# A change to a kernel

A Trainium2 kernel in raw Bass. Each change is traced through the code before it is run; then its result is given, and at the end why.

## The inputs

From the reference program:

~~~python
kernel_name = 'mk_seq_postln_d1_jaxref_r8_0f6d5a'
~~~

The reference program's inputs, by name, type and shape:

~~~text
L0_attn_x: float32 [2, 1024, 512]
L0_attn_Wq: float32 [512, 512]
L0_attn_Wk: float32 [512, 128]
L0_attn_Wv: float32 [512, 128]
L0_attn_Wo: float32 [512, 512]
L0_ffn_gate_w: float32 [16, 512]
L0_ffn_w_gate_up: float32 [16, 256, 512]
L0_ffn_w_down: float32 [16, 512, 128]
L0_ffn_shared_w_gate_up: float32 [1024, 512]
L0_ffn_shared_w_down: float32 [512, 512]
~~~

## The kernel

This version passes the check below. Parts that the changes do not touch are left out, as marked.

~~~python
from contextlib import ExitStack
import concourse.bass as bass
from concourse import mybir
F32 = mybir.dt.float32
F32R = mybir.dt.float32r
BF16 = mybir.dt.bfloat16
I32 = mybir.dt.int32
ALU = mybir.AluOpType
ACT = mybir.ActivationFunctionType
AX = mybir.AxisListType
P = 128
BATCH, SEQ, DIM = 2, 1024, 512
TOKENS = BATCH * SEQ
HEADS, KV_HEADS, HEAD = 32, 8, 16
REP = HEADS // KV_HEADS
PAIRS = HEAD // 2
KC = DIM // P
CHUNK = 512
CHUNKS = TOKENS // CHUNK
KT = SEQ // P
GROUPS = BATCH * KV_HEADS
SETS = HEADS * PAIRS // P
# ... lines 23 to 25 left out
VW = 32
EXPERTS, INTER = 16, 128
SHARED = 512 // INTER
SLOT_TILES = 2 * TOKENS // P + EXPERTS
SAFE_NORM = 160.0
LARGEST = 3.4028234663852886e38
DMA = 16
# ... lines 33 to 35 left out
def project_qkv(nc, x_t, w_qkv, cos, sin, ident_dram, q_s, k_s, m_s, values, ident, bound, loose):
    with ExitStack() as c:
        sb = lambda n, s, d=F32: c.enter_context(nc.sbuf_tensor(n, s, d))
        sem = lambda n: c.enter_context(nc.semaphore(n))
# ... lines 40 to 60 left out
        acc = [c.enter_context(nc.psum_tensor(f"acc{j}", [P, CHUNK], F32)) for j in range(COLS)]
        small = c.enter_context(nc.psum_tensor("small", [P, CHUNK], F32))
        w_in, x_in, table_in, ident_in = [sem(f"w_in{j}") for j in range(SETS + 2)], [sem("x_in0"), sem("x_in1")], sem("table_in"), sem("ident_in")
# ... lines 64 to 67 left out
        squared, summed, normed = sem("squared"), sem("summed"), sem("normed")
# ... lines 69 to 76 left out
        def _(sp):
# ... lines 78 to 93 left out
            with sp.Fori(0, CHUNKS) as n:
                col = n * CHUNK
                for s in range(N_SETS):
                    rows = P // 2 if s == 0 else P
# ... lines 98 to 113 left out
        def _(act):
# ... lines 115 to 126 left out
            with act.Fori(0, CHUNKS) as n:
                for s in range(N_SETS):
                    act.wait_ge(projected, n * COLS + 2 * s + 3)
                    act.wait_ge(summed, n * N_SETS + s + 1)
                    for half in range(2):
                        last = nc.scalar.activation(sq[:, half, :], acc[2 * s + half][:], ACT.Square)
# ... lines 133 to 204 left out
        def _(pool):
# ... lines 206 to 213 left out
            for n in range(1, CHUNKS):
# ... lines 215 to 217 left out
                nc.gpsimd.tensor_tensor(x_lo[:, :, cols], xs[n % 2][:], x_hi[:, :, cols], ALU.subtract).then_inc(x_split, 1)
        @block.tensor
        def _(pe):
# ... lines 221 to 223 left out
            with pe.Fori(0, CHUNKS) as n:
# ... lines 225 to 227 left out
                def norms(s):
                    pe.wait_ge(squared, n * N_SETS + s + 2)
                    if s == 0:
                        pe.wait_ge(normed, n + 1)
                    for half in range(2):
                        last = nc.tensor.matmul(small[32 * s:32 * s + 32, :], sum_heads[:], sq[:, half, :],
                                                start=half == 0, stop=half == 1)
                    last.then_inc(summed, 1)
                for j in range(COLS):
# ... lines 237 to 244 left out
                    for i, (k, a, b) in enumerate(terms):
                        last = nc.tensor.matmul(acc[j][:], a[:, k, j * P:(j + 1) * P], b[:, k, :],
                                                start=i == 0, stop=i == len(terms) - 1)
                    last.then_inc(projected, 1)
# ... lines 249 to 253 left out
            for n in range(CHUNKS):
                for t in range(CHUNK // P):
                    at = n * CHUNK + t * P
                    last = nc.tensor.transpose(acc[n][:, t * P:(t + 1) * P], v_t[:, at:at + P], ident[:])
                last.then_inc(v_turned, 1)
            pe.wait_ge(top_ready, 1)
            nc.tensor.transpose(small[0:1, 0:P], least_row[:], ident[:]).then_inc(top_turned, 1)
            pe.wait_ge(top_one, 2)
            nc.tensor.matmul(small[:, P:P + 1], ones_row[:], k_one[:], start=True, stop=True).then_inc(top_spread, 1)
def exact_maxima(nc, q_s, k_s, m_s, ident, bound, loose):
    with ExitStack() as c:
        sb = lambda n, s, d=F32: c.enter_context(nc.sbuf_tensor(f"em_{n}", s, d))
        sem = lambda n: c.enter_context(nc.semaphore(f"em_{n}"))
        q_st, k_st = sb("q_st", [4 * HEAD, SEQ], F32R), sb("k_st", [4 * HEAD, SEQ], F32R)
# ... lines 268 to 270 left out
        score_ps = c.enter_context(nc.psum_tensor("em_score_ps", [P, SEQ], F32))
        turn_ps = c.enter_context(nc.psum_tensor("em_turn_ps", [KT, P], F32))
# ... lines 273 to 281 left out
        def _(sp):
            def body():
                with sp.Fori(0, GROUPS) as g:
                    b, kv = g // KV_HEADS, g % KV_HEADS
# ... lines 286 to 313 left out
        def _(dve):
            def body():
# ... lines 316 to 318 left out
                with dve.Fori(0, GROUPS) as g:
                    for r in range(REP):
# ... lines 321 to 329 left out
                        nc.vector.tensor_scalar(minus[:], top[:], -1.0, None, ALU.mult).then_inc(negated, 1)
# ... lines 331 to 334 left out
                        nc.vector.tensor_tensor(m_lo[:], turn_ps[:], m_hi[:], ALU.subtract).then_inc(split, 1)
# ... lines 336 to 338 left out
        def _(pe):
            def body():
                prime(pe, scored)
                with pe.Fori(0, GROUPS) as g:
                    for r in range(REP):
# ... lines 344 to 346 left out
                        for qt in range(KT):
                            pe.wait_ge(topped, h * KT + qt + 1)
                            width = (qt + 1) * P
                            for a in range(0, width, CHUNK):
                                last = nc.tensor.matmul(score_ps[:, a:min(a + CHUNK, width)], q_st[:, qt * P:(qt + 1) * P],
                                                        k_st[:, a:min(a + CHUNK, width)], start=True, stop=True)
                            last.then_inc(scored, 1)
                        pe.wait_ge(negated, h + 1)
                        nc.tensor.transpose(turn_ps[:], minus[:], ident[:]).then_inc(turned, 1)
            where_loose(pe, body)
def attend(nc, q_s, k_s, m_s, values, bound, o_s, d_s):
    with ExitStack() as c:
        sb = lambda n, s, d=F32: c.enter_context(nc.sbuf_tensor(n, s, d))
        sem = lambda n: c.enter_context(nc.semaphore(n))
        ROWS = 4 * HEAD + 3
        SLOTS = 4
        q_st = [sb(f"q_st{p}", [P, REP, SEQ], F32R) for p in range(2)]
        k_st = [sb(f"k_st{p}", [P, SEQ], F32R) for p in range(2)]
        v_st = [sb(f"v_st{p}", [P, KT, VW]) for p in range(2)]
        prob = [sb(f"prob{j}", [P, REP, SEQ]) for j in range(SLOTS)]
        o_t = [sb(f"o_t{p}", [P, SEQ]) for p in range(2)]
        cap = sb("cap", [P, P])
        ring = [c.enter_context(nc.psum_tensor(f"ring{j}", [P, SEQ], F32)) for j in range(3)]
# ... lines 370 to 376 stand in the diff
        UNIT = []
        for kt in range(KT):
            width = SEQ - kt * P
            heads = 1 if width > CHUNK else 2 if width > CHUNK // 2 else REP
            UNIT += [(kt, h, heads) for h in range(0, REP, heads)]
# ... lines 382 to 404 left out
                if credit < cost / 2 and v < UNITS + AHEAD - 1:
                    break
                credit -= cost
                weigh_after[v].append(todo.pop(0))
        assert not todo
# ... lines 410 to 416 stand in the diff
                for r in range(2):
                    sp.dma_start(q[32 * r:32 * r + 32, :, :].bitcast(F32),
                                 q_s[bass.ds(head, REP), :, :, cols].rearrange("h a d t -> (a d) h t")).then_inc(st, DMA)
                    for s in range(2):
# ... lines 421 to 431 stand in the diff
                        g = b * KV_HEADS + i * 2 + parity
                        sp.wait_ge(scored, (g + 1) * UNITS)
                        nxt = i * 2 + 2 + parity
                        if b + 1 < BATCH:
                            load(parity, b + nxt // KV_HEADS, nxt % KV_HEADS)
                        else:
                            load(parity, b, nxt % KV_HEADS)
                        sp.wait_ge(out_copied, g + 2)
                        for h in range(REP):
                            head = (i * 2 + parity) * REP + h
                            sp.dma_start(o_s[bass.ds(head, 1), :, b * SEQ:(b + 1) * SEQ].rearrange("h d t -> (h d) t"),
                                         o_t[parity][32 * h:32 * h + HEAD, :]).then_inc(out_stored[parity], DMA)
                            sp.dma_start(d_s[bass.ds(head, 1), b * SEQ:(b + 1) * SEQ],
                                         o_t[parity][32 * h + HEAD:32 * h + HEAD + 1, :]).then_inc(out_stored[parity], DMA)
            for parity in range(2):
                sp.wait_ge(loaded[parity], (GROUPS // 2 + 1) * LOADS * DMA)
                sp.wait_ge(out_stored[parity], GROUPS // 2 * STORES * DMA + 1)
        @block.scalar
        def _(act):
            def exp_unit(g, u, first=False):
                kt, h, heads = UNIT[u]
                act.wait_ge(scored, g * UNITS + u + 1)
                if h == 0 and not (first and kt < SLOTS):
# ... lines 455 to 461 stand in the diff
                for u in range(UNITS):
                    exp_unit(g, u)
            for u in range(AHEAD):
                exp_unit(GROUPS, u)
        @block.gpsimd
        def _(pool):
# ... lines 468 to 473 stand in the diff
                                    pattern=[[1, P]], channel_multiplier=-1).then_inc(cap_made, 1)
            pool.wait_ge(cap_made, 2)
            pool.wait_ge(v_blank, 4)
            stage_v(0, 0, 0)
            with pool.Fori(0, GROUPS // 2) as i:
                for parity in range(2):
                    g = i * 2 + parity
# ... lines 481 to 483 left out
                    stage_v(1 - parity, nxt // KV_HEADS, nxt % KV_HEADS)
        @block.vector
        def _(dve):
            def mask_unit(g, u):
                kt, h, heads = UNIT[u]
                diag = prob[kt % SLOTS][:, h:h + heads, kt * P:(kt + 1) * P]
                dve.wait_ge(expd, g * UNITS + u + 1)
# ... lines 491 to 509 stand in the diff
            with dve.Fori(0, GROUPS // 2) as i:
                for parity in range(2):
                    g = i * 2 + parity
                    for u in range(AHEAD, UNITS + AHEAD):
                        if u == UNITS + AHEAD - 1:
                            dve.wait_ge(weighed, (g + 1) * KT + 1)
                            dve.wait_ge(out_stored[parity], i * (STORES * DMA) + 1)
                            nc.vector.tensor_copy(o_t[parity][:], out_ps[:]).then_inc(out_copied, 1)
                        mask_unit(g + u // UNITS, u % UNITS)
        @block.tensor
        def _(pe):
            def score(parity, u):
                kt, h0, heads = UNIT[u]
                view = unit_view(ring[u % 3], kt, heads)
                for h in range(heads):
                    for a, b, _ in halves(kt):
                        last = nc.tensor.matmul(view[:, h, a - kt * P:b - kt * P],
                                                k_st[parity][:, kt * P:(kt + 1) * P],
                                                q_st[parity][:, h0 + h, a:b], start=True, stop=True)
                last.then_inc(scored, 1)
            def weigh(parity, g, kt, half):
# ... lines 531 to 534 left out
                    pe.wait_ge(v_staged, g + 1)
                    pe.wait_ge(out_copied, g + 1)
                last_of_bank = (kt + 1) * P == HALF[bank][1]
                for h in range(REP):
                    last = nc.tensor.matmul(out_ps[32 * h:32 * h + VW, a:b], v_st[parity][:, kt, :],
                                            prob[kt % SLOTS][:, h, a:b], start=kt == 0, stop=last_of_bank)
# ... lines 541 to 548 stand in the diff
                    pe.wait_ge(expd, u - 2)
                score(0, u)
            with pe.Fori(0, GROUPS // 2) as i:
                for parity in range(2):
                    g = i * 2 + parity
                    for u in range(AHEAD, UNITS + AHEAD):
                        nxt, v = divmod(u, UNITS)
                        pe.wait_ge(expd, (g + nxt) * UNITS + LAST_IN_SLOT[v] + 1)
                        if u == UNITS:
                            pe.wait_ge(loaded[1 - parity], (i + 1 + parity) * (LOADS * DMA))
                        score(parity ^ nxt, v)
                        for kt, half in weigh_after[u]:
                            weigh(parity, g, kt, half)
def project_out(nc, x, w_o, w_gate, ident, o_s, d_s, r_s, x_s, rows, t_hi, t_lo, logits):
    with ExitStack() as c:
        sb = lambda n, s, d=F32: c.enter_context(nc.sbuf_tensor(f"po_{n}", s, d))
        sem = lambda n: c.enter_context(nc.semaphore(f"po_{n}"))
        ps = lambda n: c.enter_context(nc.psum_tensor(f"po_{n}", [P, CHUNK], F32))
        TILES = CHUNK // P
# ... lines 568 to 575 left out
        eps = sb("eps", [P, 1])
        stats = sb("stats", [P, TILES, 6])
        moments = sb("moments", [P, TILES, 2])
        spread = sb("spread", [P, TILES])
        scale = sb("scale", [P, TILES])
# ... lines 581 to 591 left out
        projected, added, counted, averaged, rooted, scaled, normed = [
            sem(n) for n in ("projected", "added", "counted", "averaged", "rooted", "scaled", "normed")]
# ... lines 594 to 598 left out
        def _(sp):
# ... lines 600 to 607 left out
            with sp.Fori(0, CHUNKS // 2) as i:
                for p in range(2):
# ... lines 610 to 612 left out
                    sp.dma_start(o_c[p][:], o_s.rearrange("(c h) d t -> (h d) c t", c=KC)[:, :, cols]).then_inc(o_in[p], DMA)
                    for k in range(KC):
                        heads = P // HEAD
                        sp.dma_start(r_c[p][:, k, :], r_s[k * heads:(k + 1) * heads, cols].unsqueeze(1).to_broadcast(
                            [heads, HEAD, CHUNK])).then_inc(r_in[p], DMA)
# ... lines 618 to 620 left out
            for n in range(CHUNKS):
                sp.wait_ge(rows_kept, (n + 1) * TILES + TILES)
                sp.dma_start(x_s[n * CHUNK:(n + 1) * CHUNK, :].rearrange("(t p) d -> p t d", p=P),
                             rows[:, n * TILES:(n + 1) * TILES, :]).then_inc(rows_out, DMA)
            sp.wait_ge(rows_out, CHUNKS * DMA)
        @block.gpsimd
        def _(pool):
            with pool.Fori(0, CHUNKS // 2) as i:
                for p in range(2):
                    n = i * 2 + p
                    pool.wait_ge(o_in[p], (i + 1) * DMA)
                    pool.wait_ge(r_in[p], (i + 1) * (KC * DMA))
                    pool.wait_ge(projected, n * TILES + 1)
                    nc.gpsimd.tensor_tensor(a_hi[p][:], o_c[p][:], r_c[p][:], ALU.mult).then_inc(a_high, 1)
                    pool.wait_ge(a_high, n + 1)
                    nc.gpsimd.tensor_tensor(o_c[p][:], o_c[p][:], r_c[p][:], ALU.mult).then_inc(divided, 1)
                    pool.wait_ge(divided, n + 1)
                    nc.gpsimd.tensor_tensor(a_lo[p][:], o_c[p][:], a_hi[p][:], ALU.subtract).then_inc(a_split, 1)
        @block.scalar
        def _(act):
# ... lines 641 to 647 left out
            with act.Fori(0, CHUNKS // 2) as i:
                for p in range(2):
                    n = i * 2 + p
                    for step in range(TILES + 2):
                        if step < TILES:
                            act.wait_ge(averaged, n * TILES + step + 1)
                            nc.scalar.activation(spread[:, step:step + 1], moments[:, step, 1:2], ACT.Sqrt,
                                                 bias=eps[:, 0:1]).then_inc(rooted, 1)
# ... lines 656 to 667 left out
        def _(dve):
# ... lines 669 to 671 left out
            nc.vector.reciprocal(den[:], den[:]).then_inc(inverted, 1)
            nc.vector.memset(eps[:], 1e-5).then_inc(eps_made, 1)
            dve.wait_ge(w_high, 1)
            nc.vector.tensor_tensor(wo_lo[:], wo[:], wo_hi[:], ALU.subtract).then_inc(w_split, 1)
            dve.wait_ge(w_high, 2)
            nc.vector.tensor_tensor(wg_lo[:], wg[:], wg_hi[:], ALU.subtract).then_inc(w_split, 1)
            with dve.Fori(0, CHUNKS // 2) as i:
                for p in range(2):
                    n = i * 2 + p
                    for step in range(TILES + 4):
                        if step < TILES:
# ... lines 683 to 688 left out
                            nc.vector.tensor_tensor(fresh[:, t, :], wo_ps[t % 2][:], row, ALU.add).then_inc(added, 1)
                            dve.wait_ge(added, n * TILES + t + 2 + TILES)
                            if t >= 1:
                                dve.wait_ge(counted, n * TILES + t)
                            nc.vector.bn_stats(stats[:, t, :], fresh[:, t, :]).then_inc(counted, 1)
                        if 2 <= step < TILES + 2:
                            t = step - 2
                            dve.wait_ge(rooted, n * TILES + t + 1)
                            if step == TILES:
                                dve.wait_ge(counted, n * TILES + TILES)
                            nc.vector.reciprocal(scale[:, t:t + 1], spread[:, t:t + 1]).then_inc(scaled, 1)
                        if 1 <= step <= TILES:
                            t = step - 1
                            nc.vector.bn_aggr(moments[:, t, :], stats[:, t, :]).then_inc(averaged, 1)
                        if 2 <= step < TILES + 2:
                            t = step - 2
                            dve.wait_ge(scaled, n * TILES + t + 1)
                            nc.vector.tensor_scalar(fresh[:, t, :], fresh[:, t, :], moments[:, t, 0:1], scale[:, t:t + 1],
                                                    ALU.subtract, ALU.mult).then_inc(normed, 1)
                        if step >= 4:
# ... lines 709 to 711 left out
                            nc.vector.tensor_tensor(t_lo[:, :, cols], turn_ps[t][:].rearrange("p (k t) -> p k t", k=KC),
                                                    t_hi[:, :, cols], ALU.subtract).then_inc(turned_low, 1)
# ... lines 714 to 718 left out
        def _(pe):
# ... lines 720 to 722 left out
            with pe.Fori(0, CHUNKS // 2) as i:
                for p in range(2):
                    n = i * 2 + p
                    def turn(t):
                        pe.wait_ge(turned_low, n * TILES + t + 1)
                        pe.wait_ge(normed, n * TILES + t + 1)
                        for k in range(KC):
                            last = nc.tensor.transpose(turn_ps[t][:, k * P:(k + 1) * P],
                                                       fresh[:, t, k * P:(k + 1) * P], ident[:])
                        last.then_inc(turned, 1)
                    for t in range(TILES):
# ... lines 734 to 738 left out
                        for j, (k, a, b) in enumerate(terms):
                            last = nc.tensor.matmul(wo_ps[t % 2][:], a[:, k, t * P:(t + 1) * P], b[:, k, :], start=j == 0,
                                                    stop=j == len(terms) - 1)
                        last.then_inc(projected, 1)
# ... lines 743 to 746 left out
                    cols = bass.ds(n * CHUNK, CHUNK)
                    terms = [(k, a, b) for k in range(KC) for a, b in ((wg_hi, t_hi), (wg_hi, t_lo), (wg_lo, t_hi))]
                    for j, (k, a, b) in enumerate(terms):
                        last = nc.tensor.matmul(logit_ps[:], a[:, k, :], b[:, k, cols], start=j == 0,
                                                stop=j == len(terms) - 1)
                    last.then_inc(gated, 1)
                    pe.wait_ge(logit_kept, n + 2)
                    pe.wait_ge(logit_done, n + 1)
                    for t in range(TILES):
                        last = nc.tensor.transpose(back_ps[:, t * P:(t + 1) * P], logit_t[:, t * P:(t + 1) * P],
# ... lines 757 to 763 stand in the diff
        ps = lambda n: c.enter_context(nc.psum_tensor(f"ff_{n}", [P, CHUNK], F32))
        TILES = CHUNK // P
        GU = 2 * INTER
        w_gu = [sb(f"w_gu{p}", [P, KC, GU]) for p in range(2)]
        w_dn = [sb(f"w_dn{p}", [P, DIM]) for p in range(2)]
        gu_hi = [sb(f"gu_hi{p}", [P, KC, GU], F32R) for p in range(2)]
        gu_lo = [sb(f"gu_lo{p}", [P, KC, GU], F32R) for p in range(2)]
        dn_hi = [sb(f"dn_hi{p}", [P, DIM], F32R) for p in range(2)]
        dn_lo = [sb(f"dn_lo{p}", [P, DIM], F32R) for p in range(2)]
        gate = [sb(f"gate{j}", [P, CHUNK]) for j in range(2)]
        act_f = [sb(f"act_f{j}", [P, CHUNK]) for j in range(2)]
        act_hi = [sb(f"act_hi{j}", [P, CHUNK], F32R) for j in range(2)]
        act_lo = [sb(f"act_lo{j}", [P, CHUNK], F32R) for j in range(2)]
# ... lines 777 to 783 stand in the diff
        downed, added = sem("downed"), sem("added")
        LOADS = 2
        block = c.enter_context(nc.Block())
        @block.sync
        def _(sp):
            prime(sp, w_split, by=2)
            with sp.Fori(0, SHARED // 2) as i:
                for p in range(2):
                    e = i * 2 + p
                    sp.wait_ge(w_split, e + 1)
# ... lines 794 to 799 stand in the diff
            def high_weights(p, e, pair):
                act.wait_ge(w_in[p], (pair + 1) * (LOADS * DMA))
                act.wait_ge(downed, e * (CHUNKS * TILES) + 1)
                nc.scalar.activation(gu_hi[p][:], w_gu[p][:], ACT.Copy)
                nc.scalar.activation(dn_hi[p][:], w_dn[p][:], ACT.Copy).then_inc(w_high, 1)
            def pair_of_parts(i, final=False):
# ... lines 806 to 823 left out
        def _(pool):
            with pool.Fori(0, SHARED // 2) as i:
                for p in range(2):
                    pool.wait_ge(w_high, i * 2 + p + 1)
                    nc.gpsimd.tensor_tensor(gu_lo[p][:], w_gu[p][:], gu_hi[p][:], ALU.subtract)
                    nc.gpsimd.tensor_tensor(dn_lo[p][:], w_dn[p][:], dn_hi[p][:], ALU.subtract).then_inc(w_split, 1)
        @block.vector
        def _(dve):
            prime(dve, acted, by=2)
            prime(dve, added, by=TILES)
            with dve.Fori(0, SHARED // 2) as i:
                for p in range(2):
                    for n in range(CHUNKS):
# ... lines 837 to 840 left out
                        nc.vector.tensor_tensor(act_f[j][:], up_ps[j][:], gate[j][:], ALU.mult).then_inc(acted, 1)
                        dve.wait_ge(act_high, u + 1)
                        nc.vector.tensor_tensor(act_lo[j][:], act_f[j][:], act_hi[j][:], ALU.subtract).then_inc(act_split, 1)
                        for t in range(TILES):
                            row = rows[:, n * TILES + t, :]
                            dve.wait_ge(downed, u * TILES + t + 2 + CHUNKS * TILES)
                            nc.vector.tensor_tensor(row, row, y_ps[t][:], ALU.add).then_inc(added, 1)
            dve.wait_ge(added, SHARED * CHUNKS * TILES + TILES)
        @block.tensor
        def _(pe):
            prime(pe, downed, by=CHUNKS * TILES + 1)
            def gate_and_up(p, e, n):
# ... lines 853 to 857 left out
                for bank, first, done in ((gate_ps[j], 0, gated), (up_ps[j], INTER, upped)):
# ... lines 859 to 864 left out
                    for m, (k, a, b) in enumerate(terms):
                        last = nc.tensor.matmul(bank[:], a[:, k, first:first + INTER], b[:, k, cols], start=m == 0,
                                                stop=m == len(terms) - 1)
                    last.then_inc(done, 1)
            def down(p, e, n):
# ... lines 870 to 872 left out
                for t in range(TILES):
                    pe.wait_ge(added, u * TILES + t + 1)
                    terms = ((act_hi[j], dn_hi[p]), (act_hi[j], dn_lo[p]), (act_lo[j], dn_hi[p]))
                    for m, (a, b) in enumerate(terms):
                        last = nc.tensor.matmul(y_ps[t][:], a[:, t * P:(t + 1) * P], b[:], start=m == 0, stop=m == 2)
                    last.then_inc(downed, 1)
# ... lines 879 to 891 left out
def route(nc, logits, slots, weights, table, owner):
    with ExitStack() as c:
        T = TOKENS // P
        TE = [P, T, EXPERTS]
        sb = lambda n, s, d=F32: c.enter_context(nc.sbuf_tensor(f"ro_{n}", s, d))
        sem = lambda n: c.enter_context(nc.semaphore(f"ro_{n}"))
        order, eq, cand, first, second, place = [sb(n, TE) for n in ("order", "eq", "cand", "first", "second", "place")]
        mask = sb("mask", TE, BF16)
        top, pick, low_top, total, inv_total = [sb(n, [P, T]) for n in ("top", "pick", "low_top", "total", "inv_total")]
        earlier, every = sb("earlier", [P, P], BF16), sb("every", [P, P], BF16)
        limits = sb("limits", [P, EXPERTS, T])
        before = sb("before", [P, EXPERTS, EXPERTS])
# ... lines 904 to 916 left out
        rank_ps = c.enter_context(nc.psum_tensor("ro_rank_ps", [P, T, EXPERTS], F32))
        count_ps = c.enter_context(nc.psum_tensor("ro_count_ps", [P, EXPERTS], F32))
        table_ps = c.enter_context(nc.psum_tensor("ro_table_ps", [P, 2, SLOT_TILES], F32))
        made, lowered, exped, chosen = sem("made"), sem("lowered"), sem("exped"), sem("chosen")
        masked, ranked, spread, tabled = sem("masked"), sem("ranked"), sem("spread"), sem("tabled")
# ... lines 922 to 952 left out
        def _(dve):
# ... lines 954 to 970 left out
            tt(logits[:], logits[:], wide(top[:]), ALU.subtract).then_inc(lowered, 1)
# ... lines 972 to 976 left out
            tt(mask[:], first[:], second[:], ALU.add).then_inc(masked, 1)
# ... lines 978 to 999 left out
            tt(by_token[:, :, 1, :], in_tile[:], wide(token_tile[:].rearrange("p c t -> p (c t)"), in_tile.shape), ALU.mult
               ).then_inc(spread, 1)
# ... lines 1002 to 1009 left out
            step(nc.vector.tensor_copy(table[:], high_id[:]))
        @block.tensor
        def _(pe):
# ... lines 1013 to 1016 left out
            for back in range(1, T):
                last = nc.tensor.matmul(rank_ps[:, back:, :].rearrange("p t e -> p (t e)"), every[:],
                                        mask[:, 0:T - back, :].rearrange("p t e -> p (t e)"), start=False,
                                        stop=back == T - 1)
            last.then_inc(ranked, 1)
            for t in range(T):
                last = nc.tensor.matmul(count_ps[:], every[:], mask[:, t, :], start=t == 0, stop=t == T - 1)
            last.then_inc(ranked, 1)
            pe.wait_ge(spread, 1)
            for t in range(2 * T):
# ... lines 1027 to 1041 stand in the diff
        acts = [sb(f"acts{j}", [P, INTER]) for j in range(2)]
        acts_t = [sb(f"acts_t{j}", [P, P]) for j in range(2)]
        y = [sb(f"y{j}", [P, DIM]) for j in range(DEPTH)]
        y_g = [sb(f"y_g{j}", [P, DIM]) for j in range(2 * DEPTH)]
        eps = sb("eps", [P, 1])
        stats, moments = sb("stats", [P, T, 6]), sb("moments", [P, T, 2])
        spread, scale = sb("spread", [P, T]), sb("scale", [P, T])
        x_ps = [ps(f"x_ps{j}", DIM) for j in range(2)]
        gu_ps = [ps(f"gu_ps{j}", CHUNK) for j in range(2)]
        t_ps = [ps(f"t_ps{j}", CHUNK) for j in range(2)]
        y_ps = [ps(f"y_ps{j}", DIM) for j in range(2)]
        w_in = sem("w_in")
        gathered = [sem(f"gathered{j}") for j in range(DEPTH)]
        stored = [sem(f"stored{j}") for j in range(DEPTH)]
        turned, kept, gated, silued, acted = [sem(n) for n in ("turned", "kept", "gated", "silued", "acted")]
        act_turned, act_kept, downed, y_kept = [sem(n) for n in ("act_turned", "act_kept", "downed", "y_kept")]
        returned = [sem(f"returned{j}") for j in range(2 * DEPTH)]
        summed, eps_made, counted, averaged, rooted, scaled, normed = [
            sem(n) for n in ("summed", "eps_made", "counted", "averaged", "rooted", "scaled", "normed")]
        finished = sem("finished")
        block = c.enter_context(nc.Block())
        @block.sync
# ... lines 1064 to 1071 stand in the diff
                    sp.wait_ge(y_kept, tile + 3)
                    sp.dma_start(y_s[bass.ds(tile * P, P), :], y[j][:]).then_inc(stored[j], DMA)
            for t in range(T):
                sp.wait_ge(normed, t + 1)
                sp.dma_start(out[t * P:(t + 1) * P, :], rows[:, t, :]).then_inc(finished, DMA)
            sp.wait_ge(finished, T * DMA)
        @block.gpsimd
        def _(pool):
            nc.gpsimd.memset(eps[:], 1e-5).then_inc(eps_made, 1)
            for tile in range(SLOT_TILES):
                if tile >= DEPTH:
                    pool.wait_ge(turned, tile - DEPTH + 1)
                nc.gpsimd.indirect_dma_start(x_g[tile % DEPTH][:], None, x_s[:], bass.IndirectOffsetOnAxis(
                    ap=table[:, tile:tile + 1], axis=0)).then_inc(gathered[tile % DEPTH], DMA)
            for j in range(DEPTH):
                pool.wait_ge(stored[j], SLOT_TILES // DEPTH * DMA + 1)
            for t in range(T):
                for choice in range(2):
                    n = 2 * t + choice
                    if n >= 2 * DEPTH:
                        pool.wait_ge(summed, n - 2 * DEPTH + 1)
                    at = choice * T + t
                    nc.gpsimd.indirect_dma_start(y_g[n % (2 * DEPTH)][:], None, y_s[:], bass.IndirectOffsetOnAxis(
                        ap=slots[:, at:at + 1], axis=0)).then_inc(returned[n % (2 * DEPTH)], DMA)
        @block.scalar
        def _(act):
            prime(act, kept, by=2)
            with act.Fori(0, SLOT_TILES // DEPTH) as i:
                for j in range(DEPTH):
                    tile = i * DEPTH + j
                    b = j % 2
                    act.wait_ge(turned, tile + 1)
                    act.wait_ge(gated, tile + 1)
                    nc.scalar.activation(x_t[b][:], x_ps[b][:].rearrange("p (k t) -> p k t", k=KC), ACT.Copy).then_inc(kept, 1)
                    act.wait_ge(gated, tile + 3)
# ... lines 1107 to 1114 stand in the diff
            def keep_result(j, tile, i):
                dve.wait_ge(downed, tile + 3)
                dve.wait_ge(stored[j], i * DMA + 1)
                nc.vector.tensor_copy(y[j][:], y_ps[j % 2][:]).then_inc(y_kept, 1)
            def activate(j, tile, i=None):
                b = j % 2
                dve.wait_ge(silued, tile + 1)
                dve.wait_ge(act_turned, tile + 1)
                nc.vector.tensor_tensor(acts[b][:], gu_ps[b][:, INTER:2 * INTER], gate[b][:], ALU.mult).then_inc(acted, 1)
                if i is not None:
                    keep_result((j - 1) % DEPTH, tile - 1, i)
                dve.wait_ge(act_turned, tile + 3)
                dve.wait_ge(downed, tile + 1)
                nc.vector.tensor_copy(acts_t[b][:], t_ps[b][:, 0:P]).then_inc(act_kept, 1)
            activate(0, 0)
            with dve.Fori(0, SLOT_TILES // DEPTH - 1) as i:
                for j in range(1, DEPTH + 1):
                    activate(j % DEPTH, i * DEPTH + j, i)
# ... lines 1133 to 1157 stand in the diff
            def turn(j, tile, i):
                pe.wait_ge(gathered[j], (i + 1) * DMA)
                pe.wait_ge(kept, tile + 1)
                for k in range(KC):
                    last = nc.tensor.transpose(x_ps[j % 2][:, k * P:(k + 1) * P], x_g[j][:, k * P:(k + 1) * P], ident[:])
                last.then_inc(turned, 1)
            def turn_acts(b, tile):
                pe.wait_ge(acted, tile + 3)
                pe.wait_ge(act_kept, tile + 1)
                nc.tensor.transpose(t_ps[b][:, 0:P], acts[b][:], ident[:]).then_inc(act_turned, 1)
            def gate_and_up(b, tile, e):
# ... lines 1169 to 1177 stand in the diff
                pe.wait_ge(y_kept, tile + 1)
                nc.tensor.matmul(y_ps[b][:], acts_t[b][:], w_dn[:, bass.ds(e, 1), :].rearrange("p e n -> p (e n)"),
                                 start=True, stop=True).then_inc(downed, 1)
            def owner_of(tile):
                return pe.value_load(owner[0:1, bass.ds(tile, 1)], min_val=0, max_val=EXPERTS - 1)
            def tile_after(j, tile, i):
                mine, last = owner_of(tile), owner_of(tile - 1)
                if i is not None:
                    turn((j + 1) % DEPTH, tile + 1, i)
# ... lines 1187 to 1195 stand in the diff
                    tile_after(j % DEPTH, i * DEPTH + j, i + (j + 1) // DEPTH)
            last = SLOT_TILES - DEPTH
            for j in range(1, DEPTH):
                tile_after(j, last + j, last // DEPTH if j + 1 < DEPTH else None)
            turn_acts(1, SLOT_TILES - 1)
            down(1, SLOT_TILES - 1, owner_of(SLOT_TILES - 1))
def layer(nc, ins, out):
    with ExitStack() as c:
        dram = lambda n, *s: nc.dram_tensor(n, s, F32).ap()
        q_s, k_s = dram("q_scratch", HEADS, 2, HEAD, TOKENS), dram("k_scratch", KV_HEADS, 2, HEAD, TOKENS)
        m_s = dram("m_scratch", HEADS, 2, TOKENS)
        o_s, d_s, r_s = dram("o_scratch", HEADS, HEAD, TOKENS), dram("d_scratch", HEADS, TOKENS), dram("r_scratch", HEADS, TOKENS)
        x_s, y_s = dram("x_scratch", TOKENS, DIM), dram("y_scratch", SLOT_TILES * P, DIM)
        sb = lambda n, s, d=F32: c.enter_context(nc.sbuf_tensor(n, s, d))
        ident = sb("ident", [P, P])
        bound, loose = sb("bound", [P, 1]), sb("loose", [1, 1], I32)
        with nc.sbuf_tensor("values", [P, TOKENS // P, P], F32) as values:
            project_qkv(nc, ins["x_t"], ins["w_qkv"], ins["cos"], ins["sin"], ins["ident"], q_s, k_s, m_s, values, ident,
                        bound, loose)
            exact_maxima(nc, q_s, k_s, m_s, ident, bound, loose)
            attend(nc, q_s, k_s, m_s, values, bound, o_s, d_s)
        rows = sb("rows", [P, TOKENS // P, DIM])
        logits = sb("logits", [P, TOKENS // P, EXPERTS])
        slots = sb("slots", [P, 2 * TOKENS // P], I32)
        weights = sb("weights", [P, 2, TOKENS // P])
        table = sb("table", [P, SLOT_TILES], I32)
        owner = sb("owner", [P, SLOT_TILES], I32)
# ... lines 1223 to 1230 stand in the diff
    x = f("L0_attn_x").reshape(TOKENS, DIM)
    w_q = f("L0_attn_Wq").reshape(DIM, SETS, SET_HEADS * PAIRS, 2)
    w_k = f("L0_attn_Wk").reshape(DIM, KV_HEADS * PAIRS, 2)
    cols = [w_k[:, :, 0], w_k[:, :, 0], w_k[:, :, 1], w_k[:, :, 1]]
    for s in range(SETS):
        cols += [w_q[:, s, :, 0], w_q[:, s, :, 1]]
    cols.append(f("L0_attn_Wv"))
    inv_freq = (1.0 / np.float32(10000.0) ** (np.arange(0, HEAD, 2, dtype=np.float32) / np.float32(HEAD))).astype(np.float32)
    ang = np.arange(SEQ, dtype=np.float32)[None, :] * np.tile(inv_freq, SET_HEADS)[:, None]
    gate = np.zeros((DIM, P), np.float32)
    gate[:, :EXPERTS] = f("L0_ffn_gate_w").T
    shared = f("L0_ffn_shared_w_gate_up").reshape(2, SHARED, INTER, DIM).transpose(1, 3, 0, 2).reshape(SHARED, DIM, 2 * INTER)
    shared_down = f("L0_ffn_shared_w_down").reshape(DIM, SHARED, INTER).transpose(1, 2, 0)
    t = np.ascontiguousarray
    return {
        "x": t(x), "x_t": t(x.T), "w_qkv": np.concatenate(cols, axis=1),
# ... lines 1247 to 1252 left out
def kernel(**inputs):
# ... lines 1254 to 1257 left out
    ins = {n: nc.dram_tensor(f"in_{n}", v.shape, mybir.dt.from_np(v.dtype), kind="ExternalInput").ap() for n, v in arrays.items()}
# ... lines 1259 to 1262 left out
~~~

## The check

Each version is built for the chip and then run in the instruction-level simulator with its race detector on. The run must end, and the outputs must be finite and agree with the reference within bounds. A version can fail by a data race, a semaphore race, a deadlock, NaN or inf, wrong values, a read of memory that it has not written, or a refusal by the build. The simulator fills memory that was never written with NaN and refuses most reads of bytes that still belong to an earlier tile.

## Change 1, to the kernel above

~~~diff
--- before.py
+++ after.py
@@ -370,7 +370,7 @@
         out_ps = c.enter_context(nc.psum_tensor("out_ps", [P, SEQ], F32))
         loaded = [sem("loaded0"), sem("loaded1")]
         LOADS, STORES = 7, 2 * REP
-        cap_made, blank, zero_made, ones_made, v_blank = sem("cap_made"), sem("blank"), sem("zero_made"), sem("ones_made"), sem("v_blank")
+        cap_made, blank, ones_made, v_blank = sem("cap_made"), sem("blank"), sem("ones_made"), sem("v_blank")
         scored, expd, masked = sem("scored"), sem("expd"), sem("masked")
         weighed = sem("weighed")
         v_staged, out_copied, out_stored = sem("v_staged"), sem("out_copied"), [sem("out_stored0"), sem("out_stored1")]
@@ -410,7 +410,7 @@
         block = c.enter_context(nc.Block())
         @block.sync
         def _(sp):
-            def load(parity, b, kv):
+            def load(parity, b, kv, first=False):
                 q, k, st = q_st[parity], k_st[parity], loaded[parity]
                 head = kv * REP
                 cols = bass.ds(b * SEQ, SEQ)
@@ -421,11 +421,12 @@
                         at = 32 * r + HEAD * s
                         sp.dma_start(k[at:at + HEAD, :].bitcast(F32), k_s[bass.ds(kv, 1), r, :, cols].rearrange(
                             "k d t -> (k d) t")).then_inc(st, DMA)
+                if first:
+                    sp.wait_ge(ones_made, 2 * parity + 2)
                 sp.dma_start(q[4 * HEAD:ROWS - 1, :, :].bitcast(F32),
                              m_s[bass.ds(head, REP), :, cols].rearrange("h a t -> a h t")).then_inc(st, DMA)
-            sp.wait_ge(ones_made, 4)
-            load(0, 0, 0)
-            load(1, 0, 1)
+            load(0, 0, 0, first=True)
+            load(1, 0, 1, first=True)
             for b in range(BATCH):
                 with sp.Fori(0, KV_HEADS // 2) as i:
                     for parity in range(2):
@@ -455,7 +456,6 @@
                     act.wait_ge(weighed, g * KT + kt - SLOTS + 2)
                 nc.scalar.activation(prob[kt % SLOTS][:, h:h + heads, kt * P:SEQ], unit_view(ring[u % 3], kt, heads),
                                      ACT.Exp, scale=SCALE).then_inc(expd, 1)
-            act.wait_ge(ones_made, 4)
             for u in range(UNITS):
                 exp_unit(0, u, first=True)
             with act.Fori(1, GROUPS) as g:
@@ -468,6 +468,15 @@
             def stage_v(parity, b, kv):
                 nc.gpsimd.tensor_copy(v_st[parity][:, :, 0:HEAD],
                                       values[:, bass.ds(b * KT, KT), bass.ds(kv * HEAD, HEAD)]).then_inc(v_staged, 1)
+            for p in range(2):
+                nc.gpsimd.memset(k_st[p][4 * HEAD:P, :].bitcast(F32), 0.0).then_inc(blank, 1)
+                pool.wait_ge(blank, 2 * p + 1)
+                nc.gpsimd.memset(q_st[p][4 * HEAD:P, :, :].bitcast(F32), 0.0).then_inc(blank, 1)
+                pool.wait_ge(blank, 2 * p + 2)
+                nc.gpsimd.memset(v_st[p][:], 0.0).then_inc(v_blank, 1)
+                pool.wait_ge(v_blank, 2 * p + 1)
+                nc.gpsimd.memset(v_st[p][:, :, HEAD:HEAD + 1], 1.0).then_inc(v_blank, 1)
+                pool.wait_ge(v_blank, 2 * p + 2)
             nc.gpsimd.memset(cap[:], LARGEST).then_inc(cap_made, 1)
             pool.wait_ge(cap_made, 1)
             nc.gpsimd.affine_select(out=cap[:], in_=cap[:], compare_op=ALU.is_ge, fill=0.0, base=0,
@@ -491,19 +500,11 @@
                 nc.vector.tensor_tensor(diag, diag, cap[:].unsqueeze(1).to_broadcast([P, heads, P]),
                                         ALU.min).then_inc(masked, 1)
             prime(dve, out_copied, *out_stored)
-            nc.vector.memset(prob[0][4 * HEAD:ROWS, :, :], 0.0).then_inc(zero_made, 1)
-            dve.wait_ge(zero_made, 1)
             for p in range(2):
-                nc.vector.memset(v_st[p][:], 0.0).then_inc(v_blank, 1)
-                nc.vector.memset(k_st[p][4 * HEAD:P, :].bitcast(F32), 0.0).then_inc(blank, 1)
-                nc.vector.memset(q_st[p][4 * HEAD:P, :, :].bitcast(F32), 0.0).then_inc(blank, 1)
                 dve.wait_ge(blank, 2 * p + 2)
                 nc.vector.memset(k_st[p][4 * HEAD:ROWS, :].bitcast(F32), 1.0).then_inc(ones_made, 1)
-                nc.vector.tensor_scalar(q_st[p][4 * HEAD:ROWS, :, :], prob[0][4 * HEAD:ROWS, :, :], 0.0,
+                nc.vector.tensor_scalar(q_st[p][4 * HEAD:ROWS, :, :], q_st[p][4 * HEAD:ROWS, :, :], 0.0,
                                         bound[4 * HEAD:ROWS, 0:1], ALU.mult, ALU.add).then_inc(ones_made, 1)
-            dve.wait_ge(v_blank, 2)
-            for p in range(2):
-                nc.vector.memset(v_st[p][:, :, HEAD:HEAD + 1], 1.0).then_inc(v_blank, 1)
             dve.wait_ge(cap_made, 2)
             for u in range(AHEAD):
                 mask_unit(0, u)
@@ -541,8 +542,6 @@
                 if half == len(halves(kt)) - 1:
                     last.then_inc(weighed, 1)
             prime(pe, weighed)
-            pe.wait_ge(ones_made, 4)
-            pe.wait_ge(v_blank, 4)
             pe.wait_ge(loaded[0], LOADS * DMA)
             for u in range(AHEAD):
                 if u >= 3:
@@ -757,7 +756,7 @@
                                                    ident[:])
                     last.then_inc(logit_back, 1)
             pe.wait_ge(logit_done, CHUNKS + 1)
-def shared_expert(nc, w_gate_up, w_down, rows, t_hi, t_lo):
+def shared_expert(nc, w_gate_up, w_down, rows, t_hi, t_lo, w_first, w_dn_all):
     with ExitStack() as c:
         sb = lambda n, s, d=F32: c.enter_context(nc.sbuf_tensor(f"ff_{n}", s, d))
         sem = lambda n: c.enter_context(nc.semaphore(f"ff_{n}"))
@@ -777,7 +776,7 @@
         gate_ps = [ps(f"gate_ps{j}") for j in range(2)]
         up_ps = [ps(f"up_ps{j}") for j in range(2)]
         y_ps = [ps(f"y_ps{t}") for t in range(TILES)]
-        w_in = [sem(f"w_in{p}") for p in range(2)]
+        w_in, ahead = [sem(f"w_in{p}") for p in range(2)], sem("ahead")
         w_high, w_split = sem("w_high"), sem("w_split")
         gated, upped, silued = sem("gated"), sem("upped"), sem("silued")
         acted, act_high, act_split = sem("acted"), sem("act_high"), sem("act_split")
@@ -794,6 +793,10 @@
                     sp.dma_start(w_gu[p][:], w_gate_up[bass.ds(e, 1)].rearrange("e (k p) n -> p (e k) n", p=P)
                                  ).then_inc(w_in[p], DMA)
                     sp.dma_start(w_dn[p][:], w_down[bass.ds(e, 1)].rearrange("e p n -> p (e n)")).then_inc(w_in[p], DMA)
+            for e in range(EXPERTS):
+                sp.dma_start(w_first[:, e, :], w_gate_up[SHARED + e, 0:P, :]).then_inc(ahead, DMA)
+                sp.dma_start(w_dn_all[:, e, :], w_down[SHARED + e]).then_inc(ahead, DMA)
+            sp.wait_ge(ahead, 2 * EXPERTS * DMA)
         @block.scalar
         def _(act):
             prime(act, silued, by=2)
@@ -1027,15 +1030,15 @@
                 last = nc.tensor.matmul(table_ps[:].rearrange("p a n -> p (a n)"), in_lane[:, t, :],
                                         by_token[:, t].rearrange("p a n -> p (a n)"), start=t == 0, stop=t == 2 * T - 1)
             last.then_inc(tabled, 1)
-def experts(nc, w_gate_up, w_down, ident, x_s, y_s, rows, slots, weights, table, owner, out):
+def experts(nc, w_gate_up, w_first, w_dn, ident, x_s, y_s, rows, slots, weights, table, owner, out):
     with ExitStack() as c:
         T = TOKENS // P
         DEPTH = 4
+        BATCH_T = 4
         sb = lambda n, s, d=F32: c.enter_context(nc.sbuf_tensor(f"ex_{n}", s, d))
         sem = lambda n: c.enter_context(nc.semaphore(f"ex_{n}"))
         ps = lambda n, w: c.enter_context(nc.psum_tensor(f"ex_{n}", [P, w], F32))
-        w_gu = sb("w_gu", [P, EXPERTS, KC, 2 * INTER])
-        w_dn = sb("w_dn", [P, EXPERTS, DIM])
+        w_rest = sb("w_rest", [P, EXPERTS, KC - 1, 2 * INTER])
         x_g = [sb(f"x_g{j}", [P, DIM]) for j in range(DEPTH)]
         x_t = [sb(f"x_t{j}", [P, KC, P]) for j in range(2)]
         gate = [sb(f"gate{j}", [P, INTER]) for j in range(2)]
@@ -1064,8 +1067,7 @@
         def _(sp):
             prime(sp, *stored)
             for e in range(EXPERTS):
-                sp.dma_start(w_gu[:, e], w_gate_up[SHARED + e].rearrange("(k p) n -> p k n", p=P)).then_inc(w_in, DMA)
-                sp.dma_start(w_dn[:, e], w_down[SHARED + e]).then_inc(w_in, DMA)
+                sp.dma_start(w_rest[:, e], w_gate_up[SHARED + e, P:DIM, :].rearrange("(k p) n -> p k n", p=P)).then_inc(w_in, DMA)
             with sp.Fori(0, SLOT_TILES // DEPTH) as i:
                 for j in range(DEPTH):
                     tile = i * DEPTH + j
@@ -1107,8 +1109,10 @@
                     act.wait_ge(acted, tile + 1)
                     nc.scalar.activation(gate[b][:], gu_ps[b][:, 0:INTER], ACT.Silu).then_inc(silued, 1)
             act.wait_ge(eps_made, 1)
-            act.wait_ge(averaged, T)
-            nc.scalar.activation(spread[:], moments[:, :, 1], ACT.Sqrt, bias=eps[:, 0:1]).then_inc(rooted, 1)
+            for t in range(0, T, BATCH_T):
+                act.wait_ge(averaged, t + BATCH_T)
+                nc.scalar.activation(spread[:, t:t + BATCH_T], moments[:, t:t + BATCH_T, 1], ACT.Sqrt, bias=eps[:, 0:1]
+                                     ).then_inc(rooted, 1)
         @block.vector
         def _(dve):
             prime(dve, acted, y_kept, act_kept, by=2)
@@ -1133,25 +1137,30 @@
             for j in range(1, DEPTH):
                 activate(j, SLOT_TILES - DEPTH + j, SLOT_TILES // DEPTH - 1)
             keep_result(DEPTH - 1, SLOT_TILES - 1, SLOT_TILES // DEPTH - 1)
-            for t in range(T):
-                for choice in range(2):
-                    n = 2 * t + choice
-                    dve.wait_ge(returned[n % (2 * DEPTH)], (n // (2 * DEPTH) + 1) * DMA)
-                    if choice:
-                        dve.wait_ge(summed, n)
-                    nc.vector.scalar_tensor_tensor(rows[:, t, :], y_g[n % (2 * DEPTH)][:], weights[:, choice, t:t + 1],
-                                                   rows[:, t, :], ALU.mult, ALU.add).then_inc(summed, 1)
-                dve.wait_ge(summed, 2 * t + 2)
-                nc.vector.bn_stats(stats[:, t, :], rows[:, t, :]).then_inc(counted, 1)
-            for t in range(T):
-                dve.wait_ge(counted, t + 1)
-                nc.vector.bn_aggr(moments[:, t, :], stats[:, t, :]).then_inc(averaged, 1)
-            dve.wait_ge(rooted, 1)
-            nc.vector.reciprocal(scale[:], spread[:]).then_inc(scaled, 1)
-            dve.wait_ge(scaled, 1)
-            for t in range(T):
-                nc.vector.tensor_scalar(rows[:, t, :], rows[:, t, :], moments[:, t, 0:1], scale[:, t:t + 1],
-                                        ALU.subtract, ALU.mult).then_inc(normed, 1)
+            def normalise(t0):
+                dve.wait_ge(rooted, t0 // BATCH_T + 1)
+                nc.vector.reciprocal(scale[:, t0:t0 + BATCH_T], spread[:, t0:t0 + BATCH_T]).then_inc(scaled, 1)
+                dve.wait_ge(scaled, t0 // BATCH_T + 1)
+                for t in range(t0, t0 + BATCH_T):
+                    nc.vector.tensor_scalar(rows[:, t, :], rows[:, t, :], moments[:, t, 0:1], scale[:, t:t + 1],
+                                            ALU.subtract, ALU.mult).then_inc(normed, 1)
+            for t0 in range(0, T, BATCH_T):
+                for t in range(t0, t0 + BATCH_T):
+                    for choice in range(2):
+                        n = 2 * t + choice
+                        dve.wait_ge(returned[n % (2 * DEPTH)], (n // (2 * DEPTH) + 1) * DMA)
+                        if choice:
+                            dve.wait_ge(summed, n)
+                        nc.vector.scalar_tensor_tensor(rows[:, t, :], y_g[n % (2 * DEPTH)][:], weights[:, choice, t:t + 1],
+                                                       rows[:, t, :], ALU.mult, ALU.add).then_inc(summed, 1)
+                    dve.wait_ge(summed, 2 * t + 2)
+                    nc.vector.bn_stats(stats[:, t, :], rows[:, t, :]).then_inc(counted, 1)
+                for t in range(t0, t0 + BATCH_T):
+                    dve.wait_ge(counted, t + 1)
+                    nc.vector.bn_aggr(moments[:, t, :], stats[:, t, :]).then_inc(averaged, 1)
+                if t0:
+                    normalise(t0 - BATCH_T)
+            normalise(T - BATCH_T)
         @block.tensor
         def _(pe):
             prime(pe, gated, act_turned, downed, by=2)
@@ -1169,9 +1178,9 @@
                 pe.wait_ge(kept, tile + 3)
                 pe.wait_ge(acted, tile + 1)
                 for k in range(KC):
-                    last = nc.tensor.matmul(gu_ps[b][:, 0:2 * INTER], x_t[b][:, k, :],
-                                            w_gu[:, bass.ds(e, 1), k, :].rearrange("p e n -> p (e n)"), start=k == 0,
-                                            stop=k == KC - 1)
+                    w = w_first[:, bass.ds(e, 1), :] if k == 0 else w_rest[:, bass.ds(e, 1), k - 1, :]
+                    last = nc.tensor.matmul(gu_ps[b][:, 0:2 * INTER], x_t[b][:, k, :], w.rearrange("p e n -> p (e n)"),
+                                            start=k == 0, stop=k == KC - 1)
                 last.then_inc(gated, 1)
             def down(b, tile, e):
                 pe.wait_ge(act_kept, tile + 3)
@@ -1187,9 +1196,9 @@
                 turn_acts(1 - j % 2, tile - 1)
                 gate_and_up(j % 2, tile, mine)
                 down(1 - j % 2, tile - 1, last)
-            pe.wait_ge(w_in, 2 * EXPERTS * DMA)
             turn(0, 0, 0)
             turn(1, 1, 0)
+            pe.wait_ge(w_in, EXPERTS * DMA)
             gate_and_up(0, 0, owner_of(0))
             with pe.Fori(0, SLOT_TILES // DEPTH - 1) as i:
                 for j in range(1, DEPTH + 1):
@@ -1223,8 +1232,10 @@
         with nc.sbuf_tensor("t_hi", [P, KC, TOKENS], F32R) as t_hi, nc.sbuf_tensor("t_lo", [P, KC, TOKENS], F32R) as t_lo:
             project_out(nc, ins["x"], ins["w_o"], ins["w_gate"], ident, o_s, d_s, r_s, x_s, rows, t_hi, t_lo, logits)
             route(nc, logits, slots, weights, table, owner)
-            shared_expert(nc, ins["w_gate_up"], ins["w_down"], rows, t_hi, t_lo)
-        experts(nc, ins["w_gate_up"], ins["w_down"], ident, x_s, y_s, rows, slots, weights, table, owner, out)
+            w_first = c.enter_context(nc.sbuf_tensor("w_first", [P, EXPERTS, 2 * INTER], F32, side="right"))
+            w_dn = c.enter_context(nc.sbuf_tensor("w_dn_all", [P, EXPERTS, DIM], F32, side="right"))
+            shared_expert(nc, ins["w_gate_up"], ins["w_down"], rows, t_hi, t_lo, w_first, w_dn)
+        experts(nc, ins["w_gate_up"], w_first, w_dn, ident, x_s, y_s, rows, slots, weights, table, owner, out)
 def arrange(a):
     import numpy as np
     f = lambda n: np.asarray(a[n])
~~~

### Trace

1. The diff, hunk by hunk.
- attend semaphores: `zero_made` is dropped.
- attend sync: `load` gains `first`. The blanket `ones_made, 4` wait becomes a wait of `2 * parity + 2` before the `m_s` DMA only.
- attend scalar: `act.wait_ge(ones_made, 4)` goes.
- attend gpsimd: blanking of `k_st`, `q_st`, `v_st` arrives, with `blank` and `v_blank`.
- attend vector: the `prob[0]` scratch and all blanking go. The `q_st` fill now runs in place.
- attend tensor: the waits on `ones_made` and `v_blank` go.
- shared_expert: new `ahead`, with 32 DMAs into `w_first` and `w_dn_all`.
- experts: `w_gu` is split into `w_first` and `w_rest`, `w_dn` is passed in, and the `w_in` wait moves and halves. The final norm is batched by 4.
- layer: two tensors are allocated with `side="right"`.

2. Pool blanking. `4 * HEAD` is 64 and `ROWS` is 67. For p=0: k rows 64:128 give blank 1, q rows 64:128 give blank 2, the `v_st` zero gives v_blank 1, and column 16 set to one gives v_blank 2. For p=1 the values are 3, 4, 3, 4. Each instruction is followed by a wait for its own value, so no later increment can meet an earlier wait. The overlapping v writes are ordered by `pool.wait_ge(v_blank, 2 * p + 1)`. The operands are in SBUF, legal for GpSimd. `stage_v(0, 0, 0)` stands after `pool.wait_ge(v_blank, 4)`. Closed.

3. Vector fill. `dve.wait_ge(blank, 2 * p + 2)` is 2 and then 4, so both memsets of that parity have landed. DVE writes k rows 64:67 to 1.0, taking `ones_made` to 1, then q rows 64:67, taking it to 2; p=1 gives 3 and 4. Does the in-place `tensor_scalar` read NaN, which times 0.0 stays NaN? No: `nc.gpsimd.memset(q_st[p][4 * HEAD:P, :, :].bitcast(F32), 0.0)` wrote those bytes. The input and output patterns are identical, not shifted, so the Vector-engine page's warning about partly overlapping operands does not bite. The pointer scalar starts at partition 64, as the stream does. The result is 0*0 + bound.

4. Sync loads. Does a DMA meet the blanking? For r=0,1 the q rows are 0:32 and 32:64. The k rows start at 0, 16, 32, 48, so all lie below 64. Only the `m_s` DMA touches 64:66, and it follows `sp.wait_ge(ones_made, 2 * parity + 2)`. Values 2 and 4 come from one in-order engine, and only the q fill of that parity reaches them. Row 66 keeps the bound. There are 2+4+1 = 7 DMAs, matching `LOADS`. The wait chain SP on DVE on Pool has no edge back: Pool's blanking waits only on itself.

5. Tensor without its waits. `pe.wait_ge(loaded[0], LOADS * DMA)` is 112, which needs all seven DMAs, including the one issued after `ones_made` 2. That value follows `blank` 2. So rows 0:64 (DMA), 64:67 (DVE) and 67:128 (Pool) of `k_st[0]` and `q_st[0]` are ordered before `score(0, 0)`. Parity 1 is first read at u == UNITS, i=0, after `loaded[1]` reaches 112, hence after `ones_made` 4. At that time DVE no longer writes `q_st[1]`.

6. Is `v_st` safe for `weigh` with the `v_blank` wait gone? `pe.wait_ge(v_staged, g + 1)` is 1 at g=0. The copy that raises it was issued after Pool saw `v_blank` 4. The condition around this wait is left out; g=0, kt=0 is the first use it has to cover. The ones column is before the copy by the same chain, since the copy writes only 0:HEAD.

7. Scalar without its wait. The wait protected `prob[0]`, then scratch for DVE. The new DVE code never names `prob[0]` before `mask_unit`, which waits `expd`. The first exp on `prob[0]` waits `scored`. The old memset covered only rows 64:67, so it initialised nothing that `weigh` relied on across 128 partitions. Closed.

8. Space during shared_expert, per partition. Base: rows 32768, logits 1024, slots 128, weights 128, table 192, owner 192, ident 512, bound and loose 8: 34952. `t_hi` and `t_lo`: 65536. `w_first` 16*256*4 = 16384, `w_dn` 16*512*4 = 32768. shared_expert: 8192+4096+8192+8192+4096+4096+4*4096 = 53248. The total is 202888, against about 208 KiB usable by the Trainium skill's SBUF page (224 KiB less 16 KiB). About 10 KB remain. In experts, 49152+49152 replaces 65536+32768: both 98304, no growth. With a right side kept apart, freeing `t_hi` and `t_lo` first is still last-in-first-out on the left. The Trainium skill does not say how the builder treats `side`; nothing printed contradicts it.

9. Early weight loads. `w_gate_up[SHARED + e, 0:P, :]` is [128, 256] into `w_first[:, e, :]` [128, 256]. `w_down[SHARED + e]` is [128, 512] into `w_dn_all[:, e, :]`. For e=0, 8, 15 the indices are 4, 12, 19 of 20 experts. `sp.wait_ge(ahead, 2 * EXPERTS * DMA)` is 512, the exact total of 32 DMAs. No shared_expert engine touches these buffers, and experts reads them only after that block's end.

10. Expert matmuls. The old k=0 held rows 0:128, which `w_first` now holds. `w_rest[:, e]` is [128, 3, 256] from rows 128:512, and k=1..3 read slots 0..2. `w_rest[:, bass.ds(e, 1), k - 1, :]` keeps three dimensions, as does the `w_first` slice, so `"p e n -> p (e n)"` fits both.
`w_in` totals 16*16 = 256, as waited. Do the two `turn` calls ahead of that wait read weights? They read `x_g` and `ident` and write `x_ps`; both `kept` waits (1 and 2) are met by the prime of 2. The first weight read, `gate_and_up(0, 0, ...)`, follows the wait.

11. Batched norm, T=16. Batch 0: t=0..3 raises `summed` to 8, `counted` to 4, `averaged` to 4. ACT then passes `averaged >= 4`, writes `spread[:, 0:4]`, `rooted` 1. DVE does batch 1, then `normalise(0)` with rooted 1, scaled 1, normed 1..4. The middle call, `normalise(4)`, waits rooted 2, which needs averaged 8, already issued. The last, `normalise(12)`, waits rooted 4 and averaged 16. No cycle: every needed `bn_aggr` precedes the wait on DVE's queue.

12. Can ACT's moments read collide with later `bn_aggr` writes? Batch 0 reads elements 1, 3, 5, 7; batch 1 writes from 8 on. `scale` is read after `scaled` 1, 2, 3, 4. `moments` as a pointer scalar is ordered through `averaged` and `rooted`. For `rows[:, t, :]`, `counted` was waited before the batch's averages, so statistics precede the overwrite. `normed` still rises in t order, so `sp.wait_ge(normed, t + 1)` names the right row.
Gathers: Pool's wait on `summed` at n=8 is 1, reached in batch 0; `normalise` adds no wait on a later gather, so no stall arises.

13. Every removed wait has a surviving chain, or the hazard it guarded is gone. The riskiest new access is PE's read of blanked rows of `q_st[0]`, closed by `pe.wait_ge(loaded[0], LOADS * DMA)` through SP's `ones_made` wait. The remaining doubt is the builder's handling of `side="right"` and unseen lines. The forecast is a pass.

Verdict before the run: it passes the check (chance of passing: 87 in 100).

### Result

The version passed the check.

## Why change 1 passed

A near version failed with a data race:

~~~text
RaceCondition: Serialization hazard (Pool instruction with Q7 core 0 writing SBUF partitions 64-79 then Pool instruction with Q7 core 4 writing SBUF partitions 64-79): the earlier instruction is Pool instruction #15 and engine Pool is only synchronized with Pool instructions through #13 when the current instruction issues; two Q7 cores both reading, or both writing, the same 16 SBUF partitions at the same time can corrupt data and hang the Pool engine (seen on trn2 hardware). Make the Pool engine wait for the earlier instruction's completion before it issues the current one.
Earlier instruction:
[cut]
~~~

From that version to this one:

~~~diff
--- before.py
+++ after.py
@@ -457,5 +457,4 @@
                 nc.scalar.activation(prob[kt % SLOTS][:, h:h + heads, kt * P:SEQ], unit_view(ring[u % 3], kt, heads),
                                      ACT.Exp, scale=SCALE).then_inc(expd, 1)
-            act.wait_ge(ones_made, 4)
             for u in range(UNITS):
                 exp_unit(0, u, first=True)
@@ -472,8 +471,11 @@
             for p in range(2):
                 nc.gpsimd.memset(k_st[p][4 * HEAD:P, :].bitcast(F32), 0.0).then_inc(blank, 1)
+                pool.wait_ge(blank, 2 * p + 1)
                 nc.gpsimd.memset(q_st[p][4 * HEAD:P, :, :].bitcast(F32), 0.0).then_inc(blank, 1)
+                pool.wait_ge(blank, 2 * p + 2)
                 nc.gpsimd.memset(v_st[p][:], 0.0).then_inc(v_blank, 1)
                 pool.wait_ge(v_blank, 2 * p + 1)
                 nc.gpsimd.memset(v_st[p][:, :, HEAD:HEAD + 1], 1.0).then_inc(v_blank, 1)
+                pool.wait_ge(v_blank, 2 * p + 2)
             nc.gpsimd.memset(cap[:], LARGEST).then_inc(cap_made, 1)
             pool.wait_ge(cap_made, 1)
@@ -541,6 +543,4 @@
                     last.then_inc(weighed, 1)
             prime(pe, weighed)
-            pe.wait_ge(ones_made, 4)
-            pe.wait_ge(v_blank, 4)
             pe.wait_ge(loaded[0], LOADS * DMA)
             for u in range(AHEAD):
~~~

The riskiest place is the blanking that moved to Pool. The two memsets `k_st[p][4 * HEAD:P, :]` and `q_st[p][4 * HEAD:P, :, :]` start at partition 64, while `v_st[p][:]` and `cap[:]` start at partition 0. Pool's Q7 cores are counted from an operand's start partition. So partitions 64-79 belong to core 0 in the first kind and to core 4 in the second. The message states the rule: two cores writing the same 16 partitions at once can corrupt data and hang the engine, even though the tensors differ.

Here `pool.wait_ge(blank, 2 * p + 2)` holds the `v_st` memset until the q memset is done. `pool.wait_ge(v_blank, 2 * p + 2)` holds the next k memset, or `cap`, until the ones column is written.

The near version lacks these waits. Its message has core 0 first and core 4 second, which fits the q memset followed by the `v_st` memset of one p; the pair is likely, since the instruction list is cut. The wait between k and q separates two operands that both start at 64, so this message does not call for it.

In the old kernel these memsets ran on Vector, outside the Pool rule. The removed `ones_made` and `v_blank` waits on tensor are covered by `loaded` and `v_staged`; the `ones_made` wait on scalar guarded the scratch use of `prob[0]` on Vector, which is gone.

On a chip. No chip run of this version is shown, and a pass in the simulator leaves that open.

The trace in hindsight. The forecast was right. Step 2 decided the risky place, but only partly: it quoted the Pool waits and closed them on semaphore values, overlapping `v_st` writes and operand legality. It never saw that a start at partition 64 followed by a start at partition 0 puts two Q7 cores on partitions 64-79. Step 13 then ranked PE's read of `q_st[0]` as riskiest, while the near version failed on the Pool writes.

The recounts hold: 112 for `loaded`, 512 for `ahead`, 256 for `w_in`, and 202888 bytes. Step 6 rested on a left-out condition, and step 8 on the builder's handling of `side="right"`; the pass settles both doubts for the build and the simulator.

To carry over. When initialising writes move to Pool, compare the start partitions of neighbouring Pool instructions: where they differ and both instructions write, or both read, the same partitions, a completion wait or an explicit drain must stand between them, even if the tensors differ.
